# A change to a kernel

A Trainium2 kernel in Tile for eight cores. Each change is traced through the code before it is run; then its result is given, and at the end why.

## The inputs

From the reference program:

~~~python
kernel_name = 'mk_xattn_ffn_d1_seqx_r8_b32f87'
~~~

The reference program's inputs, by name, type and shape, before any split over the cores:

~~~text
x: bfloat16 [16, 128, 256]
ctx_2048: bfloat16 [16, 128, 256]
L0_xattn_time_decay: bfloat16 [256]
L0_xattn_time_first: bfloat16 [256]
L0_ffn_Wg: bfloat16 [16, 256]
L0_ffn_W1: bfloat16 [16, 176, 256]
L0_ffn_W3: bfloat16 [16, 176, 256]
L0_ffn_W2: bfloat16 [16, 256, 176]
L0_ffn_Ws1: bfloat16 [352, 256]
L0_ffn_Ws3: bfloat16 [352, 256]
L0_ffn_Ws2: bfloat16 [256, 352]
~~~

## The kernel

This version passes the check below.

~~~python
import concourse.bass as bass
import concourse.tile as tile
from concourse import mybir
from concourse.masks import make_identity
F32 = mybir.dt.float32
BF16 = mybir.dt.bfloat16
U32 = mybir.dt.uint32
ALU = mybir.AluOpType
ACT = mybir.ActivationFunctionType
AX = mybir.AxisListType
EIGHT = ("core_a", "core_b", "hbm")
GROUPS = [list(range(8))]
CLAMP = 2.0e17
def input_shard_spec():
    return {
        "x": (EIGHT, None, None),
        "ctx_2048": (EIGHT, None, None),
        "L0_ffn_W1": (EIGHT, None, None),
        "L0_ffn_W3": (EIGHT, None, None),
        "L0_ffn_W2": (EIGHT, None, None),
        "L0_ffn_Ws1": (EIGHT, None),
        "L0_ffn_Ws3": (EIGHT, None),
        "L0_ffn_Ws2": (None, EIGHT),
    }
def kernel(tc, ins, outs):
    nc = tc.nc
    with (
        tc.sbuf_pool(name="const", bufs=1) as const,
        tc.sbuf_pool(name="hp", bufs=3) as hp,
        tc.psum_pool(name="ph", bufs=2) as ph,
        tc.psum_pool(name="pm", bufs=2) as pm,
        tc.psum_pool(name="pacc", bufs=2) as pacc,
        tc.manual_schedule(),
    ):
        body(tc, nc, ins, outs[0], const, hp, ph, pm, pacc)
def body(tc, nc, ins, out, const, hp, ph, pm, pacc):
    V, S, G, T = nc.vector, nc.scalar, nc.gpsimd, nc.tensor
    x, ctx = ins["x"], ins["ctx_2048"]
    def sb(shape, dt, name):
        return const.tile(shape, dt, name=name)
    def sb2(shape, dt, name):
        return [const.tile(shape, dt, name=f"{name}{b}") for b in range(2)]
    xt = sb2([128, 256], BF16, "xt")
    ct = sb2([128, 256], BF16, "ct")
    wn = [sb([128, 3, 256], BF16, "w1n"), sb([128, 3, 256], BF16, "w3n")]
    wsn = [sb([44, 256], BF16, "ws1n"), sb([44, 256], BF16, "ws3n")]
    w2n = sb([128, 2, 396], BF16, "w2n")
    ws2 = sb([128, 2, 44], BF16, "ws2")
    tdf = sb([128, 2, 2], BF16, "tdf")
    wgn = sb([16, 256], BF16, "wgn")
    flat = [ins[n].rearrange("e i d -> (e i) d") for n in ("L0_ffn_W1", "L0_ffn_W3")]
    nc.sync.dma_start(out=xt[0][:], in_=x[0])
    for w in range(2):
        nc.scalar.dma_start(out=wn[w][:, 0:2, :], in_=flat[w][0:256].rearrange("(t p) d -> p t d", p=128))
    S.preload_act_table_set("natural_log_exp_and_others")
    with nc.allow_non_contiguous_dma("small vectors"):
        G.dma_start(out=tdf[:, 0, :], in_=ins["L0_xattn_time_decay"].rearrange("(h p) -> p h", p=128))
    nc.sync.dma_start(out=xt[1][:], in_=x[1])
    nc.sync.dma_start(out=ct[0][:], in_=ctx[0])
    for w in range(2):
        nc.sync.dma_start(out=wn[w][0:96, 2, :], in_=flat[w][256:352])
    nc.sync.dma_start(out=wsn[0][:], in_=ins["L0_ffn_Ws1"][:])
    nc.sync.dma_start(out=wsn[1][:], in_=ins["L0_ffn_Ws3"][:])
    nc.sync.dma_start(out=ct[1][:], in_=ctx[1])
    nc.sync.dma_start(out=w2n[:, :, 0:176], in_=ins["L0_ffn_W2"][0].rearrange("(k p) i -> p k i", p=128))
    nc.sync.dma_start(out=w2n[:, :, 192:368], in_=ins["L0_ffn_W2"][1].rearrange("(k p) i -> p k i", p=128))
    wl = [sb([128, 512], BF16, "wl0"), sb([128, 512], BF16, "wl1"), sb([128, 560], BF16, "wl2")]
    w2l = [sb([128, 512], BF16, "w2l0"), sb([128, 256], BF16, "w2l1")]
    d2l = sb([12, 256], BF16, "d2l")
    g13 = [sb([128, 8, 512], BF16, "g13a"), sb([128, 8, 512], BF16, "g13b"), sb([128, 8, 560], BF16, "g13c")]
    g2 = [sb([128, 8, 512], BF16, "g2a"), sb([128, 8, 256], BF16, "g2b")]
    gd = sb([96, 256], BF16, "gd")
    every = [sb([128, 8, 256], BF16, "every0"), sb([128, 8, 256], BF16, "every1")]
    pieces = [(g13[0], wl[0]), (g13[1], wl[1]), (g13[2], wl[2]), (g2[0], w2l[0]), (g2[1], w2l[1]), (gd, d2l)]
    epst = sb([128, 1], F32, "epst")
    G.memset(epst[:], 1e-5)
    idf = sb([128, 128], F32, "idf")
    make_identity(nc, idf[:])
    idb = sb([128, 128], BF16, "idb")
    G.tensor_copy(idb[:], idf[:])
    with nc.allow_non_contiguous_dma("small vectors"):
        G.dma_start(out=tdf[:, 1, :], in_=ins["L0_xattn_time_first"].rearrange("(h p) -> p h", p=128))
        G.dma_start(out=ws2[:], in_=ins["L0_ffn_Ws2"].rearrange("(k p) i -> p k i", p=128))
    G.dma_start(out=wgn[:], in_=ins["L0_ffn_Wg"][:])
    with tc.collective(
        replica_groups=GROUPS, shared_outs=[p[0][:] for p in pieces] + [e[:] for e in every], sems=9
    ) as cc:
        rest(tc, nc, out, cc, locals())
def rest(tc, nc, out, cc, env):
    const, hp, ph, pm, pacc = (env[k] for k in ("const", "hp", "ph", "pm", "pacc"))
    V, S, G, T, sb, sb2 = (env[k] for k in ("V", "S", "G", "T", "sb", "sb2"))
    xt, ct, wn, wsn, w2n, ws2, tdf, wgn = (env[k] for k in ("xt", "ct", "wn", "wsn", "w2n", "ws2", "tdf", "wgn"))
    wl, w2l, d2l, g13, g2, gd, every, pieces = (env[k] for k in ("wl", "w2l", "d2l", "g13", "g2", "gd", "every", "pieces"))
    epst, idf, idb = (env[k] for k in ("epst", "idf", "idb"))
    neghalf = sb([128, 1], F32, "neghalf")
    G.memset(neghalf[:], -0.5)
    g8 = sb([128, 2, 8], F32, "g8")
    dl = sb2([128, 2, 128], F32, "dl")
    E = sb2([128, 2, 128], BF16, "E")
    A = sb2([128, 2, 128], F32, "A")
    B = sb2([128, 2, 128], F32, "B")
    for b in range(2):
        G.memset(dl[b][:, :, 0:1], 0.0)
        G.memset(E[b][:, :, 0:1], 1.0)
        G.memset(A[b][:, :, 0:1], 0.0)
        G.memset(B[b][:, :, 0:1], 0.0)
    G.memset(g8[:], -3.0e38)
    iota4 = sb([128, 16, 4], F32, "iota4")
    G.iota(iota4[:], pattern=[[1, 16], [0, 4]], base=0, channel_multiplier=0, allow_small_or_imprecise_dtypes=True)
    st = sb2([128, 6], F32, "st")
    mv = sb2([128, 2], F32, "mv")
    rs = sb2([128, 1], F32, "rs")
    kt = sb2([128, 256], F32, "kt")
    v = sb2([128, 2, 128], BF16, "v")
    wv = sb([128, 2], F32, "wv")
    nwv = sb([128, 2], F32, "nwv")
    uv = sb([128, 2], F32, "uv")
    kp = [None, None]
    vp = [None, None]
    wlv = [t[:, 0:512].rearrange("p (k w c) -> p k w c", k=2, w=2) for t in wl]
    wld = wl[2][:, 512:560].rearrange("p (k w c) -> p k w c", k=2, w=2)
    def rstd(b):
        S.activation(rs[b][:], mv[b][:, 1:2], ACT.Ln, bias=epst[:])
        S.activation(rs[b][:], rs[b][:], ACT.Exp, scale=-0.5)
    def centre(b):
        kp[b] = pacc.tile([128, 2, 128], F32, name="kp", tag="acc")
        V.tensor_scalar(kt[b][:], xt[b][:], mv[b][:, 0:1], rs[b][:], ALU.subtract, ALU.mult)
        for h in range(2):
            T.transpose(kp[b][:, h, :], kt[b][:, h * 128 : (h + 1) * 128], idf[:])
    def vtrans(b):
        vp[b] = pm.tile([128, 2, 128], BF16, name="vp", tag="m")
        for h in range(2):
            T.transpose(vp[b][:, h, :], ct[b][:, h * 128 : (h + 1) * 128], idb[:])
    pwa = ph.tile([128, 2, 2, 256], BF16, name="pwa", tag="h1")
    pwb = ph.tile([128, 2, 2, 140], BF16, name="pwb", tag="h3")
    def wtrans(t, w):
        for k in range(2):
            T.transpose(pwa[:, k, w, t * 128 : (t + 1) * 128], wn[w][:, t, k * 128 : (k + 1) * 128], idb[:])
    def wtrans2(w):
        for k in range(2):
            T.transpose(pwb[:, k, w, 0:96], wn[w][0:96, 2, k * 128 : (k + 1) * 128], idb[0:96, 0:96])
            T.transpose(pwb[:, k, w, 96:140], wsn[w][:, k * 128 : (k + 1) * 128], idb[0:44, 0:44])
    V.bn_stats(st[0][:], xt[0][:])
    V.bn_aggr(mv[0][:], st[0][:])
    rstd(0)
    S.activation(nwv[:], tdf[:, 0, :], ACT.Exp)
    V.bn_stats(st[1][:], xt[1][:])
    wtrans(0, 0)
    wtrans(0, 1)
    centre(0)
    V.bn_aggr(mv[1][:], st[1][:])
    rstd(1)
    V.tensor_scalar(wv[:], nwv[:], -1.0, None, ALU.mult)
    V.tensor_copy(uv[:], tdf[:, 1, :])
    vtrans(0)
    S.copy(wlv[0], pwa[:, :, :, 0:128])
    for w in range(2):
        wtrans(1, w)
    centre(1)
    for w in range(2):
        wtrans2(w)
    vtrans(1)
    wgt = sb([128, 2, 16], F32, "wgt")
    S.copy(v[0][:], vp[0][:])
    S.copy(wlv[1][:, :, :, 0:48], pwa[:, :, :, 128:176])
    S.copy(wlv[1][:, :, :, 64:128], pwa[:, :, :, 176:240])
    sent = [0]
    def send(n):
        for _ in range(n):
            i = sent[0]
            sent[0] += 1
            dst, src = pieces[i]
            pat = "R p f -> S p R f" if i < 5 else "R p f -> S (R p) f"
            inc = cc.remote_dma_broadcast_einops(dst[:], src[:], remote_sem=cc.sems[i], repeat=pat)
            cc.wait_inc(cc.sems[i], inc, acquire=[dst[:]])
    send(1)
    P = sb2([128, 2, 128], F32, "P")
    X1 = sb2([128, 2, 128], BF16, "X1")
    X2 = sb2([128, 2, 128], BF16, "X2")
    e2v = sb2([128, 2, 128], BF16, "e2v")
    Ev = sb2([128, 2, 128], F32, "Ev")
    D = sb2([128, 2, 128], F32, "D")
    y = sb2([128, 2, 128], F32, "y")
    yp = [None, None]
    x1 = sb2([128, 256], F32, "x1")
    xn = sb2([128, 256], F32, "xn")
    xnt = sb2([128, 2, 128], BF16, "xnt")
    xnf = sb2([128, 2, 128], F32, "xnf")
    def wkv_max(b):
        for h in range(2):
            V.tensor_tensor_scan(P[b][:, h, :], wv[:, h : h + 1].to_broadcast([128, 128]), kp[b][:, h, :], -1.0e38, ALU.add, ALU.max)
        for h in range(2):
            V.tensor_tensor(dl[b][:, h, 1:], kp[b][:, h, 1:], P[b][:, h, :-1], ALU.subtract)
    def wkv_exp(b, which):
        for i in which:
            for h in range(2):
                if i == 0:
                    S.activation(X2[b][:, h, :], dl[b][:, h, :], ACT.Exp, bias=nwv[:, h : h + 1])
                elif i == 1:
                    S.activation(X1[b][:, h, :], dl[b][:, h, :], ACT.Exp, bias=wv[:, h : h + 1], scale=-1.0)
                else:
                    S.activation(E[b][:, h, 1:], dl[b][:, h, 1:], ACT.Exp, bias=uv[:, h : h + 1])
    def wkv_min(b, eng):
        V.tensor_scalar(X2[b][:], X2[b][:], 1.0, None, ALU.min)
        V.tensor_scalar(X1[b][:], X1[b][:], 1.0, None, ALU.min)
        eng.tensor_tensor(e2v[b][:], X2[b][:], v[b][:], ALU.mult)
    def wkv_clamp(b, eng):
        eng.tensor_scalar(E[b][:, :, 1:], E[b][:, :, 1:], CLAMP, None, ALU.min)
    def wkv_scan(b, dst, add, halves=(0, 1)):
        for h in halves:
            V.tensor_tensor_scan(dst[b][:, h, 1:], X1[b][:, h, 0:127], add[b][:, h, 0:127], 0.0, ALU.mult, ALU.add)
    def wkv_den(b):
        V.tensor_tensor(D[b][:], B[b][:], E[b][:], ALU.add)
        G.tensor_tensor(Ev[b][:], E[b][:], v[b][:], ALU.mult)
        S.activation(D[b][:], D[b][:], ACT.Ln)
        S.activation(D[b][:], D[b][:], ACT.Exp, scale=-1.0)
    def wkv_y(b):
        for h in range(2):
            V.tensor_tensor(A[b][:, h], A[b][:, h], Ev[b][:, h], ALU.add)
        yp[b] = pacc.tile([128, 256], F32, name="yp", tag="acc") if b else pm.tile([128, 256], F32, name="yp", tag="m")
        T.matmul(yp[b][:], idb[:], xt[b][:], start=True, stop=False)
        for h in range(2):
            V.tensor_tensor(y[b][:, h], A[b][:, h], D[b][:, h], ALU.mult)
            T.matmul(yp[b][:, h * 128 : (h + 1) * 128], y[b][:, h, :], idf[:], is_transpose=True, start=False, stop=(h == 1))
    st2 = sb2([128, 2, 6], F32, "st2")
    def ln2_stats(b):
        for h in range(2):
            V.bn_stats(st2[b][:, h], yp[b][:, h * 128 : (h + 1) * 128])
        V.bn_aggr(mv[b][:], st2[b][:])
        if b == 0:
            S.activation(rs[b][:], mv[b][:, 1:2], ACT.Ln, bias=epst[:])
            S.activation(rs[b][:], rs[b][:], ACT.Exp, scale=-0.5)
        else:
            G.tensor_scalar(rs[b][:], mv[b][:, 1:2], 1e-5, None, ALU.add)
            G.tensor_tensor(rs[b][:], rs[b][:], neghalf[:], ALU.pow)
    xp = [None, None]
    def ln2_v(b, h):
        c = slice(h * 128, (h + 1) * 128)
        V.tensor_scalar(xn[b][:, c], yp[b][:, c], mv[b][:, 0:1], rs[b][:], ALU.subtract, ALU.mult)
    def ln2_t(b, h):
        if h == 0:
            xp[b] = pm.tile([128, 2, 128], F32, name="xp", tag="m")
        T.transpose(xp[b][:, h, :], xn[b][:, h * 128 : (h + 1) * 128], idf[:])
    def ln2_out(b):
        V.tensor_copy(xnt[b][:, 0], xp[b][:, 0])
        if b == 0:
            V.tensor_copy(xnt[b][:, 1], xp[b][:, 1])
        else:
            S.copy(xnt[b][:, 1], xp[b][:, 1])
        if b == 1:
            S.copy(xnf[b][:], xp[b][:])
    def keep(b):
        S.copy(x1[b][:], yp[b][:])
    def fill(n):
        for _ in range(n):
            T.matmul(warm[:], idb[:], wl[0][:, 0:256], start=True, stop=True)
    G.tensor_copy(
        w2n[:, :, 0:384].rearrange("p k (g c) -> p k g c", c=192)[:, :, :, 176:192],
        ws2[:, :, 0:32].rearrange("p k (g c) -> p k g c", c=16),
    )
    G.tensor_copy(w2n[:, :, 384:396], ws2[:, :, 32:44])
    pw2 = ph.tile([128, 4, 256], BF16, name="pw2", tag="h1")
    for t in range(4):
        n = 128 if t < 3 else 12
        for k in range(2):
            T.transpose(pw2[0:n, t, k * 128 : (k + 1) * 128], w2n[:, k, t * 128 : t * 128 + n], idb[:])
    pg = ph.tile([128, 2, 16], BF16, name="pg", tag="h3")
    for k in range(2):
        T.transpose(pg[:, k, :], wgn[:, k * 128 : (k + 1) * 128], idb[0:16, 0:16])
    warm = pacc.tile([128, 256], F32, name="warm", tag="acc")
    wkv_max(0)
    wkv_exp(0, (0, 1, 2))
    S.copy(wlv[1][:, :, :, 48:64], pwb[:, :, :, 96:112])
    wkv_max(1)
    send(1)
    fill(8)
    wkv_exp(1, (0, 2))
    wkv_min(0, V)
    wkv_scan(0, B, X2, (0,))
    wkv_clamp(0, V)
    wkv_scan(0, B, X2, (1,))
    wkv_den(0)
    wkv_scan(0, A, e2v)
    wkv_exp(1, (1,))
    S.copy(v[1][:], vp[1][:])
    wkv_y(0)
    fill(14)
    S.copy(wlv[2][:, :, :, 0:16], pwa[:, :, :, 240:256])
    S.copy(wlv[2][:, :, :, 16:112], pwb[:, :, :, 0:96])
    S.copy(wlv[2][:, :, :, 112:128], pwb[:, :, :, 112:128])
    S.copy(wld, pwb[:, :, :, 128:140])
    S.copy(w2l[0][:], pw2[:, 0:2, :].rearrange("p t c -> p (t c)"))
    wkv_clamp(1, G)
    wkv_min(1, G)
    wkv_scan(1, B, X2, (0,))
    ln2_stats(0)
    wkv_scan(1, B, X2, (1,))
    S.copy(w2l[1][:], pw2[:, 2, :])
    S.copy(wgt[:], pg[:])
    send(1)
    wkv_den(1)
    S.preload_act_table_set("silu_and_others")
    S.copy(d2l[:], pw2[0:12, 3, :])
    send(3)
    for h in range(2):
        ln2_v(0, h)
        ln2_t(0, h)
    wkv_scan(1, A, e2v, (0,))
    ln2_out(0)
    wkv_scan(1, A, e2v, (1,))
    CB = [sb([128, 8, 128], BF16, f"CB{b}{j}") for b in range(2) for j in range(3)]
    CB = [CB[0:3], CB[3:6]]
    for b in range(2):
        G.memset(CB[b][1][32:64], 1.0)
    cdram = nc.dram_tensor("cdram", [2, 2, 8, 128], BF16)
    cT = sb2([16, 128], BF16, "cT")
    cb = sb2([128, 16], BF16, "cb")
    def logits(b):
        lp = pacc.tile([128, 16], F32, name="lp", tag="acc")
        for k in range(2):
            T.matmul(lp[:], xnf[b][:, k, :], wgt[:, k, :], start=(k == 0), stop=(k == 1))
        return lp
    def gate(b, lp):
        t = lambda shape, dt, name: const.tile(shape, dt, name=f"{name}{b}")
        g4 = lambda ap: ap.rearrange("p (g c) -> p g c", c=4)
        V.tensor_reduce(g8[:, b, 0:4], g4(lp[:]), AX.X, ALU.max)
        yield
        m8 = t([128, 8], F32, "m8")
        V.max(m8[:], g8[:, b])
        yield
        i8 = t([128, 8], U32, "i8")
        V.max_index(i8[:], m8[:], g8[:, b])
        nb = t([128, 1], F32, "nb")
        V.tensor_scalar(nb[:], m8[:, 0:1], -0.5, None, ALU.mult)
        th = t([128, 16], F32, "th")
        S.activation(th[:], lp[:], ACT.Tanh, bias=nb[:], scale=0.5)
        yield
        oh = t([128, 4, 2], F32, "oh")
        V.tensor_tensor(oh[:], iota4[:, 0:4, 0:2], i8[:, 0:2].unsqueeze(1).to_broadcast([128, 4, 2]), ALU.not_equal)
        yield
        gm = t([128, 4], F32, "gm")
        V.tensor_reduce(gm[:], oh[:], AX.X, ALU.min)
        den = t([128, 16], F32, "den")
        V.tensor_scalar(den[:], th[:], -1.0, 1.0, ALU.mult, ALU.add)
        yield
        ml = t([128, 16], F32, "ml")
        V.scalar_tensor_tensor(g4(ml[:]), gm[:].unsqueeze(2).to_broadcast([128, 4, 4]), -1.0e30, g4(lp[:]), ALU.mult, ALU.add)
        V.reciprocal(den[:], den[:])
        yield
        m8b = t([128, 8], F32, "m8b")
        V.max(m8b[:], ml[:])
        ex = t([128, 16], F32, "ex")
        sm = t([128, 1], F32, "sm")
        V.scalar_tensor_tensor(ex[:], th[:], 1.0, den[:], ALU.add, ALU.mult, accum_out=sm[:])
        yield
        i8b = t([128, 8], U32, "i8b")
        V.max_index(i8b[:], m8b[:], ml[:])
        V.reciprocal(sm[:], sm[:])
        yield
        ohb = t([128, 16, 4], F32, "ohb")
        V.tensor_tensor(ohb[:], iota4[:], i8b[:, 0:4].unsqueeze(1).to_broadcast([128, 16, 4]), ALU.is_equal)
        yield
        sel = t([128, 16], F32, "sel")
        V.tensor_reduce(sel[:], ohb[:], AX.X, ALU.add)
        yield
        V.scalar_tensor_tensor(cb[b][:], ex[:], sm[:], sel[:], ALU.mult, ALU.mult)
        yield
    cp = [None, None]
    def turn(b):
        cp[b] = pm.tile([16, 128], BF16, name="cp", tag="m")
        T.transpose(cp[b][:], cb[b][:], idb[:])
    def spread(b):
        S.copy(cT[b][:], cp[b][:])
        nc.sync.dma_start(out=cdram[b].rearrange("e r t -> r e t"), in_=cT[b][:])
        for j, e, lo, hi in ((0, 0, 0, 128), (2, 1, 0, 112), (1, 0, 0, 48), (1, 1, 64, 128)):
            nc.sync.dma_start(
                out=CB[b][j][lo:hi].rearrange("p r t -> p (r t)"),
                in_=cdram[b, e].rearrange("r t -> (r t)").partition_broadcast(hi - lo),
            )
    gd13 = sb([128, 2, 2, 96], BF16, "gd13")
    H = sb2([128, 24, 128], BF16, "H")
    groups = [(j, q) for j in range(3) for q in range(2)] + [(3, 0)]
    HD = sb([96, 2, 128], BF16, "HD")
    pp = {}
    def mm1(b, gi):
        j, q = groups[gi]
        pp[b, gi] = [ph.tile([128, 4, 128], F32, name=f"p{w}", tag=("h1", "h3")[w]) for w in range(2)]
        for w in range(2):
            for i in range(4):
                for k in range(2):
                    lhs = g13[j][:, q * 4 + i, (k * 2 + w) * 128 : (k * 2 + w + 1) * 128]
                    T.matmul(pp[b, gi][w][:, i, :], lhs, xnt[b][:, k, :], start=(k == 0), stop=(k == 1))
    def mmd():
        pp["d"] = [ph.tile([96, 2, 128], F32, name=f"pd{w}", tag=("h1", "h3")[w]) for w in range(2)]
        for w in range(2):
            for b in range(2):
                for k in range(2):
                    T.matmul(pp["d"][w][:, b, :], gd13[:, k, w, :], xnt[b][:, k, :], start=(k == 0), stop=(k == 1))
    ss = {}
    def sil(*key, via_act=False):
        p1, p3 = pp.pop(key if len(key) > 1 else key[0])
        s = hp.tile(list(p1.shape), BF16, name="s", tag="sd" if key[0] == "d" else "s")[:]
        S.activation(s, p1[:], ACT.Silu)
        p3 = p3[:]
        if via_act:
            t = hp.tile([128, 4, 128], BF16, name="h3s")[:]
            S.copy(t, p3)
            p3 = t
        ss[key] = s, p3
    def h3(*key, eng=None):
        dst = HD[:] if key[0] == "d" else H[key[0]][:, key[1] * 4 : key[1] * 4 + 4, :]
        (eng or V).tensor_tensor(dst, *ss.pop(key), ALU.mult)
    def scale(b, gi, eng):
        j, q = groups[gi]
        n = 112 if j == 2 else 128
        hh = H[b][0:n, gi * 4 : gi * 4 + 4, :]
        eng.tensor_tensor(hh, hh, CB[b][j][0:n, q * 4 : q * 4 + 4, :], ALU.mult)
    acc = {}
    def stage2(b, gi, d0=0, d1=256, first=None, last_=None):
        first = gi == 0 if first is None else first
        last_ = gi == 6 if last_ is None else last_
        j, q = groups[gi]
        n = 4 if j < 3 else 1
        if (b, d0) not in acc:
            acc[b, d0] = (pm if d0 else pacc).tile([128, d1 - d0], F32, name="acc", tag="m" if d0 else "acc")
        for i in range(n):
            r = q * 4 + i
            lhs = HD[:, b, :] if j == 3 else H[b][:, gi * 4 + i, :]
            rhs = gd[:, d0:d1] if j == 3 else (
                g2[0][:, r, j * 256 + d0 : j * 256 + d1] if j < 2 else g2[1][:, r, d0:d1])
            T.matmul(acc[b, d0][:], lhs, rhs, start=(first and i == 0), stop=(last_ and i == n - 1))
    last = [None]
    osb = sb2([128, 256], BF16, "osb")
    ov = out.rearrange("(r b) t d -> b t r d", b=2)
    def share(i, b, d0, d1):
        last[0] = V.tensor_tensor(osb[b][:, d0:d1], acc[b, d0][:], x1[b][:, d0:d1], ALU.add)
        dst = every[b][:, :, d0:d1]
        inc = cc.remote_dma_broadcast_einops(dst, osb[b][:, d0:d1], remote_sem=cc.sems[6 + i], repeat="R p f -> S p R f")
        cc.wait_inc(cc.sems[6 + i], inc, acquire=[dst])
    def store(b, eng=nc.sync, r0=0, r1=8):
        return eng.dma_start(out=ov[b][:, r0:r1], in_=every[b][:, r0:r1])
    step = lambda g, n: [next(g, None) for _ in range(n)]
    mm1(0, 0)
    sil(0, 0)
    S.copy(xnf[0][:], xp[0][:])
    wkv_y(1)
    h3(0, 0)
    ln2_stats(1)
    mm1(0, 1)
    sil(0, 1)
    keep(0)
    g0 = gate(0, logits(0))
    mm1(0, 2)
    h3(0, 1)
    step(g0, 1)
    ln2_v(1, 0)
    ln2_v(1, 1)
    sil(0, 2)
    step(g0, 2)
    mm1(0, 3)
    h3(0, 2)
    step(g0, 2)
    sil(0, 3)
    ln2_t(1, 0)
    ln2_t(1, 1)
    h3(0, 3)
    ln2_out(1)
    mm1(0, 4)
    step(g0, 4)
    sil(0, 4)
    mm1(0, 5)
    step(g0, 2)
    h3(0, 4)
    sil(0, 5)
    g1 = gate(1, logits(1))
    turn(0)
    spread(0)
    keep(1)
    step(g1, 1)
    h3(0, 5)
    G.tensor_copy(
        gd13[:].rearrange("p k w (r c) -> p (k w) r c", c=12),
        g13[2][:, :, 512:560].rearrange("p r (a c) -> p a r c", c=12),
    )
    mm1(1, 0)
    sil(1, 0, via_act=True)
    step(g1, 2)
    mm1(1, 1)
    step(g1, 2)
    h3(1, 0)
    sil(1, 1, via_act=True)
    step(g1, 5)
    mm1(1, 2)
    h3(1, 1)
    step(g1, 2)
    sil(1, 2, via_act=True)
    mm1(1, 3)
    turn(1)
    h3(1, 2)
    sil(1, 3)
    spread(1)
    mmd()
    h3(1, 3)
    sil("d")
    h3("d")
    mm1(1, 4)
    sil(1, 4)
    scale(0, 0, V)
    scale(0, 2, G)
    scale(0, 4, G)
    scale(0, 1, V)
    stage2(0, 0)
    h3(1, 4)
    scale(0, 3, V)
    scale(0, 5, V)
    stage2(0, 1)
    stage2(0, 3)
    mm1(1, 5)
    sil(1, 5, via_act=True)
    for gi in (2, 5, 4, 6):
        stage2(0, gi)
    scale(1, 0, V)
    h3(1, 5)
    scale(1, 1, V)
    scale(1, 4, G)
    share(0, 0, 0, 256)
    store(0, r1=4)
    scale(1, 5, V)
    scale(1, 2, V)
    scale(1, 3, V)
    order = (0, 1, 6, 4, 5, 2, 3)
    for i, (d0, d1) in enumerate(((0, 128), (128, 256))):
        for gi in order:
            stage2(1, gi, d0, d1, first=gi == order[0], last_=gi == order[-1])
        share(1 + i, 1, d0, d1)
    late = store(0, eng=S, r0=4)
    tc.add_manual_dep(
        late.ins,
        last[0].ins.name,
        mybir.DependencyInfo(mybir.DependencyClass.Sync, mybir.DependencyReason.DATA),
        reason="the last exchange goes first",
    )
    store(1)
~~~

## The check

Each version is built for the chip and then run in the instruction-level simulator with its race detector on. The run must end, and the outputs must be finite and agree with the reference within bounds. A version can fail by a data race, a semaphore race, a deadlock, NaN or inf, wrong values, a read of memory that it has not written, or a refusal by the build. The simulator fills memory that was never written with NaN and refuses most reads of bytes that still belong to an earlier tile. Tile gives a tile its slot at its first write; tiles of one tag take their slots in the order in which the code first writes them, while other ready work may be reordered; a deadlock over slots is found when the kernel is built.

## Change 1, to the kernel above

~~~diff
--- before.py
+++ after.py
@@ -1,7 +1,9 @@
 import concourse.bass as bass
 import concourse.tile as tile
 from concourse import mybir
+from concourse.libnrt import PhysicalAddress
 from concourse.masks import make_identity
+from concourse.replica_groups import get_dma_mask_from_physical, logical_to_physical_core_id
 F32 = mybir.dt.float32
 BF16 = mybir.dt.bfloat16
 U32 = mybir.dt.uint32
@@ -397,10 +399,12 @@
                 for k in range(2):
                     T.matmul(pp["d"][w][:, b, :], gd13[:, k, w, :], xnt[b][:, k, :], start=(k == 0), stop=(k == 1))
     ss = {}
-    def sil(*key, via_act=False):
+    def sil(*key, via_act=False, between=None):
         p1, p3 = pp.pop(key if len(key) > 1 else key[0])
         s = hp.tile(list(p1.shape), BF16, name="s", tag="sd" if key[0] == "d" else "s")[:]
         S.activation(s, p1[:], ACT.Silu)
+        if between is not None:
+            between()
         p3 = p3[:]
         if via_act:
             t = hp.tile([128, 4, 128], BF16, name="h3s")[:]
@@ -432,13 +436,33 @@
     last = [None]
     osb = sb2([128, 256], BF16, "osb")
     ov = out.rearrange("(r b) t d -> b t r d", b=2)
-    def share(i, b, d0, d1):
+    def finish(b, d0, d1):
         last[0] = V.tensor_tensor(osb[b][:, d0:d1], acc[b, d0][:], x1[b][:, d0:d1], ALU.add)
-        dst = every[b][:, :, d0:d1]
-        inc = cc.remote_dma_broadcast_einops(dst, osb[b][:, d0:d1], remote_sem=cc.sems[6 + i], repeat="R p f -> S p R f")
-        cc.wait_inc(cc.sems[6 + i], inc, acquire=[dst])
-    def store(b, eng=nc.sync, r0=0, r1=8):
+    def share(*parts):
+        for arm in tc.SwitchCoreId([mybir.EngineType.Pool]):
+            me = arm.logical % 8
+            base = arm.logical - me
+            phys = [logical_to_physical_core_id(base + r, arm.node_id_4) for r in range(8)]
+            if me:
+                pa = PhysicalAddress.from_phys(phys[0], node_id=arm.node_id_4)
+                mask = get_dma_mask_from_physical(arm.pa.phys, phys[0])
+                for i, b, d0, d1 in parts:
+                    cc.remote_dma(
+                        every[b][:, me, d0:d1],
+                        osb[b][:, d0:d1],
+                        remote_sem=cc.sems[6 + i],
+                        pid=pa.pnc,
+                        routing_id=pa.rid,
+                        dma_engine_mask=mask,
+                    )
+            else:
+                total = sum(get_dma_mask_from_physical(p, phys[0]).bit_count() for p in phys[1:])
+                for i, b, d0, d1 in parts:
+                    cc.wait_inc(cc.sems[6 + i], total, acquire=[every[b][:, :, d0:d1]])
+    def store(b, eng=nc.sync, r0=1, r1=8):
         return eng.dma_start(out=ov[b][:, r0:r1], in_=every[b][:, r0:r1])
+    def store_own(b):
+        nc.sync.dma_start(out=ov[b][:, 0], in_=osb[b][:])
     step = lambda g, n: [next(g, None) for _ in range(n)]
     mm1(0, 0)
     sil(0, 0)
@@ -483,8 +507,7 @@
         g13[2][:, :, 512:560].rearrange("p r (a c) -> p a r c", c=12),
     )
     mm1(1, 0)
-    sil(1, 0, via_act=True)
-    step(g1, 2)
+    sil(1, 0, via_act=True, between=lambda: step(g1, 2))
     mm1(1, 1)
     step(g1, 2)
     h3(1, 0)
@@ -523,21 +546,17 @@
     h3(1, 5)
     scale(1, 1, V)
     scale(1, 4, G)
-    share(0, 0, 0, 256)
-    store(0, r1=4)
+    finish(0, 0, 256)
+    share((0, 0, 0, 256))
+    store_own(0)
+    store(0)
     scale(1, 5, V)
     scale(1, 2, V)
     scale(1, 3, V)
     order = (0, 1, 6, 4, 5, 2, 3)
-    for i, (d0, d1) in enumerate(((0, 128), (128, 256))):
-        for gi in order:
-            stage2(1, gi, d0, d1, first=gi == order[0], last_=gi == order[-1])
-        share(1 + i, 1, d0, d1)
-    late = store(0, eng=S, r0=4)
-    tc.add_manual_dep(
-        late.ins,
-        last[0].ins.name,
-        mybir.DependencyInfo(mybir.DependencyClass.Sync, mybir.DependencyReason.DATA),
-        reason="the last exchange goes first",
-    )
+    for gi in order:
+        stage2(1, gi, first=gi == order[0], last_=gi == order[-1])
+    finish(1, 0, 256)
+    share((1, 1, 0, 256))
+    store_own(1)
     store(1)
~~~

### Trace

1. Hunks in order.
- Imports: `PhysicalAddress`, `get_dma_mask_from_physical`, `logical_to_physical_core_id`.
- `sil` gains `between`, called after the Silu and before the optional `S.copy(t, p3)`. It touches tags `h1`, `h3`, `s`, `sd`, `h3s`.
- `share` is split into `finish` (osb, acc, x1) and a per-core `share` on the Pool engine (`every`, `cc.sems[6 + i]`).
- `store` now defaults to rows 1..7, and `store_own` writes row 0 from `osb`.
- `sil(1, 0, ...)` takes `step(g1, 2)` inside it.
- The tail: batch 1 becomes one 256-wide accumulation, sent on `sems[7]`. The Activation-queue store and its manual dependency are gone.

2. Does `between` reorder the gate generator wrongly? Before it, `step(g1, 1)` has run `V.tensor_reduce(g8[:, 1, 0:4], ...)`. The two steps inside `between` run `V.max`, then `V.max_index`, `nb` and the Tanh `th`. The remaining calls stay `2`, `5`, `2`, so the total is 1+2+2+5+2 = 12 against 11 yields, and `next(g, None)` absorbs the surplus. `cb[1]` is written before `turn(1)`, as before. Only the Scalar order of Tanh and `S.copy(t, p3)` swaps. The copy reads p3 of group (1,0) and Tanh reads lp1, which are separate tiles. Closed.

3. Could that swap block a slot? The Tanh waits for `nb`, which waits for `m8`, which waits for lp1 from `logits(1)`, all issued earlier. None of them needs the h3 slot that `S.copy` releases: the next h1/h3 tiles come from `mm1(1, 1)`, later in the code. No cycle.

4. PSUM for the new accumulator. `stage2(1, gi, first=..., last_=...)` uses d0=0, so `acc[1, 0]` is `[128, 256]` F32, 1 KiB per partition, tag `acc` in pacc, bufs 2. The order of that tag is kp0, kp1, warm, yp1, lp0, lp1, acc(0,0), acc(1,0). yp1 is last read by `keep(1)`, and lp1 is last read by `ml` in g1. Both are issued before the second-stage products, and acc(0,0) is freed by `finish(0, 0, 256)`, which is also issued before acc(1,0)'s first write. The tile in `pm` for columns 128..255 has disappeared, which only lowers pressure. Slots close.

5. Accumulation flags. The order is 0, 1, 6, 4, 5, 2, 3. The first matmul has gi=0, i=0, so start is true. A middle one, gi=6, has n=1 with lhs `HD[:, 1, :]` (96 partitions) and rhs `gd[:, 0:256]`. The last, gi=3, i=3, has stop true. One tile holds one group, so no second start clears its bits; the Trainium skill's PSUM page makes a start clear a whole bank by quadrant, and here only one group is open in it. For gi=4, q=0, j=2, rhs is `g2[1][:, r, 0:256]`, width 256. Closed.

6. `finish(1, 0, 256)` adds `acc[1, 0]` and `x1[1]` into `osb[1]`, one PSUM input and one SBUF input on Vector. That is legal, and `keep(1)` wrote x1[1]. Closed.

7. Semaphores in `share`. With base 0, cores 1..7 each send `osb[b]` to core 0, slot `every[b][:, me, :]`, with `remote_sem=cc.sems[6 + i]`; i is 0 for b=0 and 1 for b=1, so sems 6 and 7 are separate. Core 0 waits for `total`, the sum of the seven masks' bit counts. Whether each send adds exactly its mask's bit count is decided inside `cc.remote_dma`, which is not printed. The same mask function feeds both sides, so the formula is consistent. `sems[8]` is left without increment or wait. No wait can be met by another batch's increments.

8. Data on core 0. Remote writes land in rows 1..7 of `every[b]`; row 0 is not written. `store` reads only rows 1..7, after the acquire. `store_own(0)` writes `ov[0][:, 0]` from `osb[0]`; row 0 belongs to core 0. All eight rows of core 0's `out` are right. `osb[b]` is written once, so an outstanding remote read meets no rewrite. The missing late-store dependency was there only so that the last exchange goes first.

9. Data on cores 1..7. Who writes `every[b]` on core 3? Formerly every core broadcast, so all eight rows arrived and `wait_inc` covered them. Now the `if me:` arm sends to `phys[0]` only, and the address `every[b][:, 3, ...]` names memory on core 0. Core 3's arm has no `wait_inc`, and nothing sends to core 3. Yet `store(0)` and `store(1)` stand outside the switch and run on every core: `out=ov[b][:, r0:r1], in_=every[b][:, r0:r1]` with r0=1. `every` is a const tile with no memset, so core 3 copies 128 x 7 x 256 bf16 values per batch of never-written SBUF, filled with NaN, into its output.

10. Row 0 on core 3: `store_own` writes core 3's own result at `ov[b][:, 0]`, the place of rank 0's rows. So even the finite part of core 3's output is that of another row. Nothing printed restricts the output to core 0; there is no output shard specification, and the original filled `out` on all eight cores. Which core's output is compared is not on the page.

11. Weighing. Schedule, PSUM, semaphores and core 0's data hold. On cores 1..7 the stores of `every` copy NaN on every schedule. This is met as an unwritten source read by a DMA, and since such memory is NaN-filled rather than refused, it should surface as NaN in the outputs of seven cores. Wrong rows come second. If only core 0's output is compared and a plain copy of NaN is tolerated, the version would pass, with the riskiest access the store of `every` closed by core 0's `wait_inc(..., total, ...)`. The forecast is NaN in an output, with substantial doubt.

Verdict before the run: it produces NaN or inf (chance of passing: 42 in 100).

### Result

The version read memory that it had not written, or went out of bounds.

~~~text
concourse.bass_interp.WorkerFailure: Worker process crashed during simulation: 5 (exit code 1), 6 (exit code 1), 7 (exit code 1)
Worker 5 raised RuntimeError: Attempt to read data for sbuf tensor every0_149 (id: 30) accessed memory that's uninitialized
(The other workers' errors are in this exception's `raised`, and on stderr.)
~~~

## Trying a fix

Step 9 found this fault: worker 5 stops on `every0_149`, which is `every[0]`, read by the unconditional `store(0)`; only core 0 receives rows. `store(1)` and step 10's `store_own` repeat the slip. All stores belong in core 0's arm, issued from Pool, the switch's only engine.

~~~diff
--- before.py
+++ after.py
@@ -460,8 +460,10 @@
                 for i, b, d0, d1 in parts:
                     cc.wait_inc(cc.sems[6 + i], total, acquire=[every[b][:, :, d0:d1]])
+                    store_own(b)
+                    store(b, eng=G)
     def store(b, eng=nc.sync, r0=1, r1=8):
         return eng.dma_start(out=ov[b][:, r0:r1], in_=every[b][:, r0:r1])
     def store_own(b):
-        nc.sync.dma_start(out=ov[b][:, 0], in_=osb[b][:])
+        G.dma_start(out=ov[b][:, 0], in_=osb[b][:])
     step = lambda g, n: [next(g, None) for _ in range(n)]
     mm1(0, 0)
@@ -549,6 +551,4 @@
     finish(0, 0, 256)
     share((0, 0, 0, 256))
-    store_own(0)
-    store(0)
     scale(1, 5, V)
     scale(1, 2, V)
@@ -559,4 +559,2 @@
     finish(1, 0, 256)
     share((1, 1, 0, 256))
-    store_own(1)
-    store(1)
~~~

Cores 1 to 7 no longer read `every`, and core 0's store waits for its arm's `total` before reading rows 1 to 7. No Pool compute lies between the two `share` calls, so that wait closes no cycle. The main risk is that `out` now stays unwritten on seven cores, which fails if their outputs are compared. Local DMAs inside a Pool arm are also new, as is the still untested count from `cc.remote_dma`. Chance of passing: 60 in 100.

The patched version passed the check.

The run confirms that with both stores in core 0's arm no core reads unwritten `every`, and that DMAs in a Pool arm build and run; it was not run on a chip. This cures the fault. Given up: the Sync queue for these stores, and every write of `out` on cores 1 to 7. Core 0's Pool now waits for the rows inside its arm. `store_own` did not repeat the read fault: it reads `osb`, which `finish` writes on every core. Moving only the two `store` calls was not tested, nor was an arm on the Sync engine.

## Why change 1 failed

The message gives the deciding rule: a DMA store's read of uninitialized SBUF is refused at the read. Padding the count at the join on the other cores let the DMA issue there without any data having come. Before the change, the broadcast filled all eight rows on every core. On a chip the DMA would copy leftover bytes into rows of `out` on cores 1 to 7, which the check does not compare, while core 0's rows still arrive; not run on a chip.

The trace in hindsight. The trace reached the real cause but forecast the wrong form of failure. Step 9 decided it.

Step 11 is false in "since such memory is NaN-filled rather than refused": the DMA's read itself was refused, before any output was compared. Step 9's "copies 128 x 7 x 256 bf16 values" and step 11's "copy NaN on every schedule" fall with it; the size is right, but the refused read completed no such copy.

The patched version settles step 10's doubt as far as the check goes: it leaves `out` unwritten on cores 1 to 7 and passes, so the values there do not decide the result.

Step 7 rested on the unprinted inside of `cc.remote_dma`; the passing run agrees with its count.

To carry over. When a broadcast is narrowed, check on every core each later read of receive-buffer rows that no longer arrive and that nothing else has written, even for rows whose values nobody compares. For a store from SBUF, the simulator refuses the unwritten read itself.
